# A change to a kernel

A Trainium2 kernel in raw Bass. Each change is traced through the code before it is run; then its result is given, and at the end why.

## The inputs

From the reference program:

~~~python
kernel_name = 'mk_hybrid_d1_jaxref_r4_d95e26'
~~~

The reference program's inputs, by name, type and shape:

~~~text
L0_attn_a_x: float32 [4, 1024, 256]
L0_attn_a_W1: float32 [256, 768]
L0_attn_a_b1: float32 [768]
L0_attn_a_Wp: float32 [256, 256]
L0_attn_a_bp: float32 [256]
L0_attn_b_Wq: float32 [256, 256]
L0_attn_b_Wk: float32 [256, 256]
L0_attn_b_Wv: float32 [256, 256]
L0_attn_b_Wo: float32 [256, 256]
L0_attn_b_last_k_init: float32 [63, 16, 16]
L0_attn_b_last_v_init: float32 [63, 16, 16]
L0_ffn_w_gate: int32 [768, 256]
L0_ffn_w_up: int32 [768, 256]
L0_ffn_w_down: int32 [256, 768]
~~~

## The kernel

This version passes the check below. Parts that the changes do not touch are left out, as marked.

~~~python
from contextlib import ExitStack
import numpy as np
import concourse.bass as bass
from concourse import mybir
P = 128
B, S, E = 4, 1024, 256
HEADS, DH = 16, 16
GROUPS, HG = 4, 4
W = 64
HIDDEN = 768
NT = S // P
HALF = S // 2
KPAD = W + S + W
# ... lines 14 to 17 left out
M_HID = HIDDEN // P
# ... lines 19 to 22 left out
RING = 3
V_FIRST = 3
ALU = mybir.AluOpType
ACT = mybir.ActivationFunctionType
AX = mybir.AxisListType
# ... lines 28 to 30 left out
I32 = mybir.dt.int32
class Plan:
    def __init__(self, causal):
        self.causal = causal
        self.vt = NT if causal else NT + 1
        self.n_j = NT if causal else NT + 1
        self.last = (3, 7) if causal else (4, 8)
        self.opens = (0, 0) if causal else (0, 4)
        self.a_units = [u for i in range(NT) for u in self.units(i, P * (i + 1) if causal else P + W)]
# ... lines 40 to 44 left out
        self.ring = [e for e in self.events if e[0] in "QATB"]
        kinds = ["MD" if e[0] in "MD" else e[0] for e in self.events]
        self.nth = {e: kinds[:n].count(kinds[n]) for n, e in enumerate(self.events)}
        self.slot = {e: (n + 2) % RING for n, e in enumerate(self.ring)}
        self.before = {e: self.ring[n - RING] if n >= RING else None for n, e in enumerate(self.ring)}
# ... lines 50 to 52 left out
    def a_width(self, i):
        return P * (i + 1) if self.causal else P + W
    def queries(self, j):
        if self.causal:
# ... lines 57 to 60 left out
    def order(self, lead):
        events = []
        pe = dve = act = 0.0
        free = [0.0] * RING
# ... lines 65 to 71 left out
        def early(kind, p, n):
            nonlocal pe, dve, act
            events.append((kind, p, n))
            if kind == "Q":
                pe = max(pe, free[-RING]) + 2.7
                act = max(act, pe) + 1.8
                dve = max(dve, act - 0.9) + 1.8
                free.append(act)
                stacked[p, n] = max(dve + 2.0, max(stacked.values(), default=0.0) - 2.0) + 8.5
            else:
                pe += 0.9
                act = max(act, pe) + 0.3
                dve = max(dve, act) + 0.35
        def flush(now, force=lambda e: False):
            nonlocal pe, dve, act
            while later:
# ... lines 88 to 94 left out
                if kind == "T":
                    pe = max(pe, at, free[-RING]) + 0.3
# ... lines 97 to 99 left out
                elif kind == "V":
                    pe = max(pe, at) + 0.0017 * self.b_width(k)
                    if k in self.last:
                        later.append((pe + 0.2, ("C" if g < GROUPS - 1 else "D", g, self.last.index(k))))
                elif kind == "C":
                    act = max(act, at) + 0.5
                    later.append((act + 2.8, ("R", g, k)))
                elif kind == "R":
                    dve = max(dve, at) + 0.15
                    later.append((dve + 2.8, ("M", g, k)))
                elif kind == "M":
                    dve = max(dve, at) + 1.2
                    later.append((dve + 0.1, ("H", g, k)))
                elif kind == "D":
                    dve = max(dve, at) + 4.6
                    later.append((dve + 0.1, ("H", g, k)))
                elif kind == "H":
                    act = max(act, at) + 0.5
                    later.append((act + 1.5, ("K", g, k)))
                elif kind == "K" and (g, k) == (GROUPS - 1, 0):
                    for t in range(4):
                        later.append((at + 3.0 + 0.9 * t, ("O", 0, t)))
# ... lines 122 to 131 stand in the diff
            gb, kb = divmod(b_next, self.n_b)
            start = max(pe, free[-RING])
            a_at = float("inf")
            if ga < GROUPS and (ga < 2 or (ga - 2) in rows_at):
                need = (ga // 2, 1 if self.a_units[ka][0] >= 4 else 0)
                a_at = max(start, stacked.get(need, float("inf")))
            can_b = gb < GROUPS and gb in rows_at and rows_at[gb] <= max(start, act)
            if fill and not can_b and a_at > pe + 0.3:
                early(*fill.pop(0))
                continue
# ... lines 142 to 147 left out
            if can_a and (not can_b or a_work < b_work + lead):
                i, _, heads, _ = self.a_units[ka]
                w = heads * self.a_width(i)
                pe = max(pe, free[-RING], a_at) + 0.05 + 0.12 * heads + 0.00042 * w
# ... lines 152 to 158 left out
            else:
                while b_next == 0 and fill:
                    early(*fill.pop(0))
# ... lines 162 to 166 left out
                pe = max(pe, free[-RING], rows_at[gb]) + 0.05 + 0.08 * heads + 0.00042 * w
# ... lines 168 to 172 left out
                if kb + 1 in self.b_upto:
                    later.append((act + (1.2 if self.causal else 0.1), ("V", gb, j)))
        flush(float("inf"))
        return max(pe, dve, act), events
PLANS = (Plan(True), Plan(False))
A_BASE = (0, GROUPS * PLANS[0].n_a)
B_BASE = (0, GROUPS * PLANS[0].n_b)
V_BASE = (0, GROUPS * PLANS[0].n_j)
A_ALL = A_BASE[1] + GROUPS * PLANS[1].n_a
B_ALL = B_BASE[1] + GROUPS * PLANS[1].n_b
V_ALL = V_BASE[1] + GROUPS * PLANS[1].n_j
# ... lines 184 to 191 stand in the diff
    img_gu = nc.dram_tensor("img_gu", [P, 6144], F32, kind="Internal").ap()
    ones_dram = nc.dram_tensor("ones_dram", [2, HEADS * KPAD], BF16, kind="Internal").ap()
    with ExitStack() as ctx:
        where = [16512]
        def region(size):
            at = where[0]
            where[0] += (size + 31) // 32 * 32
            assert where[0] <= nc.sbuf_usable_end, where[0]
            return at
        def at(name, address, shape, dt):
            return nc.alloc_sbuf_tensor_at(name, shape, dt, offset=address)
        def sb(name, shape, dt):
            n = int(np.prod(shape[1:])) * (2 if dt == BF16 else 4)
            return at(name, region(n), shape, dt)
        def sem(name):
            return ctx.enter_context(nc.semaphore(name))
        ring = ctx.enter_context(nc.psum_tensor("ring", [P, RING, 2, 512], F32))
        opsum = ctx.enter_context(nc.psum_tensor("opsum", [P, 2, 512], F32))
        X = sb("X", [P, NT, E], F32)
        r_xt = region(18432 + 12288)
        xt_hi = at("xt_hi", r_xt, [P, 2, KPAD], F32R)
        xt_lo = at("xt_lo", r_xt + 2 * KPAD * 4, [P, 2, KPAD], F32R)
# ... lines 214 to 224 left out
        raw_i = [at(f"raw_i{i}", r_z + 36864 * i, [P, 3072], I32) for i in range(2)]
        st_hi = [at(f"st_hi{i}", r_z + 36864 * i + 12288, [P, 3072], F32R) for i in range(2)]
        st_lo = [at(f"st_lo{i}", r_z + 36864 * i + 24576, [P, 3072], F32R) for i in range(2)]
# ... lines 228 to 231 left out
        gate = at("gate", r_p, [P, 2, HALF], F32)
        hid = at("hid", r_p + 4096, [P, 2, HALF], F32)
        xn = at("xn", r_p + 28672, [P, 4, E], F32)
        V = sb("V", [P, NT + 1, HEADS, DH, 2], F32)
# ... lines 236 to 239 left out
        w_dn_sb = sb("w_dn_sb", [P, M_HID, 512], F32R)
# ... lines 241 to 243 left out
        x_next = at("x_next", r_o, [P, NT, E], F32)
        ident = sb("ident", [P, P], F32)
        ident_b = sb("ident_b", [P, P], BF16)
        mask_a = [sb("mask_a0", [P, P], BF16), sb("mask_a1", [P, P + W], BF16)]
        mask_b = sb("mask_b", [P, P + W], BF16)
        peak = sb("peak", [P, 2, 32], F32)
        peak_b = sb("peak_b", [32, 2, P], BF16)
        bias_p = sb("bias_p", [P, E], F32)
        bias_qk = sb("bias_qk", [P, 4], F32)
        bias_q4 = sb("bias_q4", [P, 4], F32)
        v_pre = sb("v_pre", [W, E], F32)
        k_pre = sb("k_pre", [P, 2, 3, W], BF16)
        stats = sb("stats", [P, NT, 6], F32)
        mv = sb("mv", [P, NT, 2], F32)
        std = sb("std", [P, NT], F32)
        rstd = sb("rstd", [P, NT], F32)
# ... lines 260 to 265 stand in the diff
        ones_b = at("ones_b", r_p + 8192, [P, 2, 144], BF16)
        bv_col = at("bv_col", r_p + 9216, [P, 2], F32)
        bv_all = at("bv_all", r_p + 9344, [P, 2, P], F32)
        s_small = sem("small_loaded")
        s_raw = [sem("raw_loaded0"), sem("raw_loaded1")]
        s_split = sem("weights_split")
# ... lines 272 to 277 stand in the diff
        go_on = {n: sem(f"go_on_{n}") for n in ("pool", "dve", "act", "pe")}
        out_stored = sem("out_stored")
        x_free = sem("x_free")
        names = {}
        for n in ("x_in qkv_in wp_in gu_in ones_in kpads stats_done aggr_done std_done rstd_done xn_done "
                  "turned xhi_done xlo_done qk_ready qk_evac part_hi part_rest part_mid part_lo stack0 stack1 stack2 "
                  "v_ready v_half v_done masked direct a_ready a_max t_ready peak_hi peak_done peak_rows "
                  "b_ready exp_done pv_done o_copied sums_out0 sums_out1 rsum_done rsum_back0 rsum_back1 "
                  "bcast_done on_f on_hi_done on_lo_done packed0 packed1 x_bias proj_ready res_half res_done "
                  "gu_ready gate_done hid_done h_hi_done h_lo_done table_in").split():
            names[n] = sem(n)
        (x_in, qkv_in, wp_in, gu_in, ones_in, kpads, stats_done, aggr_done, std_done, rstd_done, xn_done,
         turned, xhi_done, xlo_done, qk_ready, qk_evac, part_hi, part_rest, part_mid, part_lo, stack0, stack1, stack2,
         v_ready, v_half, v_done, masked, direct, a_ready, a_max, t_ready, peak_hi, peak_done, peak_rows,
         b_ready, exp_done, pv_done, o_copied, sums_out0, sums_out1, rsum_done, rsum_back0, rsum_back1,
         bcast_done, on_f, on_hi_done, on_lo_done, packed0, packed1, x_bias, proj_ready, res_half, res_done,
         gu_ready, gate_done, hid_done, h_hi_done, h_lo_done, table_in) = names.values()
# ... lines 295 to 298 left out
        totals = {
            x_in: 16, qkv_in: 32, wp_in: 32, gu_in: 64, ones_in: 32, kpads: 2,
            stats_done: 4 * NT, aggr_done: 4 * NT, std_done: 8, rstd_done: 8, xn_done: 4 * NT,
            turned: 8, xhi_done: 8, xlo_done: 8,
# ... lines 303 to 309 left out
            proj_ready: 4 * NT, res_half: 4 * NT, res_done: 4 * NT,
            gu_ready: 24, gate_done: 24, hid_done: 24, h_hi_done: 24, h_lo_done: 24, table_in: 8,
        }
        assert set(totals) == set(names.values())
        first = {x_in: 16, qkv_in: 16, stats_done: NT, aggr_done: NT, std_done: 2, rstd_done: 2, xn_done: NT,
                 turned: 2, xhi_done: 2, xlo_done: 2}
        counted = range(min(s.num for s in totals), max(s.num for s in totals) + 1)
        assert len(counted) == len(totals)
        weights = [(att_a, 2 * 768, False), (att_b, 2 * 768, False), (w_dn, M_HID * 256, True),
# ... lines 319 to 324 left out
        def flat(slot):
            return ring[:, slot, :, :].rearrange("p a c -> p (a c)")
        def heads_of(slot, unit, width):
            return flat(slot).rearrange("p (h c) -> p h c", c=unit[3])[:, 0:unit[2], 0:width]
        def part_of(n):
# ... lines 330 to 332 left out
            return k_part[:, heads, :, cols(h)]
        def proj_bank(t):
            return (ring[:, 2, 0, :], ring[:, 2, 1, :], opsum[:, 0, :])[t % 3]
        def normed(g):
            return osb if g == GROUPS - 1 else onf
        def cols(h):
            return slice(W + HALF * h, W + HALF * h + HALF)
        @block.gpsimd
        def _(pool):
            pool.memset(ident[:], 0.0).then_inc(s_pool, 1)
            pool.memset(mask_f[:], MASKED).then_inc(s_pool, 1)
            pool.wait_ge(s_pool, 1)
            pool.affine_select(out=ident[:], in_=ident[:], compare_op=ALU.not_equal, fill=1.0, base=0,
                               pattern=[[-1, P]], channel_multiplier=1).then_inc(s_pool, 1)
            pool.wait_ge(s_pool, 3)
            pool.affine_select(out=mask_f[:, 0, 0:P], in_=mask_f[:, 0, 0:P], compare_op=ALU.is_gt, fill=0.0,
                               base=0, pattern=[[1, P]], channel_multiplier=-1).then_inc(s_pool, 1)
            for n, lo in ((1, 1), (2, 0)):
                m = mask_f[:, n, :]
                pool.affine_select(out=m, in_=m, compare_op=ALU.is_gt, fill=0.0, base=lo,
                                   pattern=[[-1, P + W]], channel_multiplier=1).then_inc(s_pool, 1)
            pool.wait_ge(s_pool, 6)
            for n, lo in ((1, 1), (2, 0)):
                m = mask_f[:, n, :]
                pool.affine_select(out=m, in_=m, compare_op=ALU.is_ge, fill=MASKED, base=lo + W - 1,
                                   pattern=[[-1, P + W]], channel_multiplier=1).then_inc(s_pool, 1)
            pool.memset(ones_b[:], 1.0).then_inc(s_pool, 1)
            pool.memset(table[:], 0.0).then_inc(s_pool, 1)
            for t in (xt_hi, xt_lo):
                for c in (0, W + S):
                    pool.memset(t[:, :, c:c + W].bitcast(F32), 0.0).then_inc(s_pool, 1)
            pool.memset(V[:], 1.0).then_inc(s_pool, 1)
# ... lines 365 to 370 left out
            with pool.Fori(0, B):
                for a in range(2):
# ... lines 373 to 377 left out
                    if a == 0:
                        pool.wait_ge(x_free, 1)
                        pool.tensor_tensor(X[:], x_next[:], bias_p[:, None, :].to_broadcast([P, NT, E]),
# ... lines 381 to 385 left out
                    for e in plan.events:
# ... lines 387 to 392 left out
                        elif a == 0 and kind == "B" and k + 1 in plan.b_upto:
# ... lines 394 to 401 left out
                    for k in range(12):
# ... lines 403 to 405 left out
                        pool.tensor_tensor(h_lo[:, m, c], hid[:, k % 2, :], h_hi[:, m, c].bitcast(F32),
# ... lines 407 to 409 left out
        def _(dve):
            for n, (_, width, ints) in enumerate(weights):
# ... lines 412 to 415 left out
                if ints:
                    dve.tensor_copy(raw[i][:, 0:width], raw_i[i][:, 0:width]).then_inc(s_split, 1)
                    dve.wait_ge(s_split, 3 * n + 1)
                else:
                    dve.engine_nop().then_inc(s_split, 1)
                if n == 2:
                    src = raw[i][:, 0:width].rearrange("p (m c) -> p m c", m=M_HID)
                    hi, lo = w_dn_sb[:, :, 0:256], w_dn_sb[:, :, 256:512]
                else:
                    src, hi, lo = raw[i][:, 0:width], st_hi[i][:, 0:width], st_lo[i][:, 0:width]
                dve.tensor_copy(hi, src).then_inc(s_split, 1)
                dve.wait_ge(s_split, 3 * n + 2)
                dve.tensor_tensor(lo, src, hi.bitcast(F32), ALU.subtract).then_inc(s_split, 1)
# ... lines 429 to 434 stand in the diff
            dve.tensor_copy(mask_a[1][:], mask_f[:, 1, :]).then_inc(s_split, 1)
            dve.tensor_copy(mask_b[:], mask_f[:, 2, :]).then_inc(s_split, 1)
            for m in range(4):
                dve.tensor_scalar(bias_q4[:, m:m + 1], bias_qk[:, m:m + 1], (QSCALE, 1.0)[m % 2], None,
                                  ALU.mult).then_inc(s_split, 1)
            done = 3 * len(weights) + 8
            dve.tensor_copy(k_pre[:, :, 0, :], k_raw[:]).then_inc(s_split, 1)
            for n in range(2):
                dve.wait_ge(s_split, done + 1)
                src = k_raw[:] if n == 0 else k_res[:, :, 0, :]
                dve.tensor_tensor(k_res[:, :, n, :], src, k_pre[:, :, n, :], ALU.subtract).then_inc(s_split, 1)
                dve.wait_ge(s_split, done + 2)
                dve.tensor_copy(k_pre[:, :, n + 1, :], k_res[:, :, n, :]).then_inc(s_split, 1)
                done += 2
            dve.wait_ge(s_split, done + 1)
            dve.wait_ge(s_bias, 2)
            dve.tensor_tensor(bias_p[:], bias_p[:], ring[:, 0, 0, 0:E], ALU.add).then_inc(s_bias, 1)
# ... lines 452 to 456 left out
            def stats_of(n, t):
                src = x_next if n == 3 else X
                if n < 3:
                    dve.wait_ge(res_done, NT * n + t + 1)
                dve.bn_stats(stats[:, t, :], src[:, t, :]).then_inc(stats_done, 1)
                dve.wait_ge(stats_done, NT * (n % 4) + t + 1)
                dve.bn_aggr(mv[:, t, :], stats[:, t, :]).then_inc(aggr_done, 1)
            def scale(n, h, base):
                src = x_next if n == 3 else X
                dve.wait_ge(std_done, 2 * base + h + 1)
                dve.reciprocal(rstd[:, 4 * h:4 * h + 4], std[:, 4 * h:4 * h + 4]).then_inc(rstd_done, 1)
                dve.wait_ge(rstd_done, 2 * base + h + 1)
                if 2 * base + h:
                    dve.wait_ge(turned, 2 * base + h)
                for t in range(4 * h, 4 * h + 4):
                    dve.tensor_scalar(xn[:, t % 4, :], src[:, t, :], mv[:, t, 0:1], rstd[:, t:t + 1],
                                      ALU.subtract, ALU.mult).then_inc(xn_done, 1)
            def second_part(h, base):
                dve.wait_ge(xhi_done, 2 * base + h + 1)
                dve.tensor_tensor(xt_lo[:, :, cols(h)], ring[:, h, :, :], xt_hi[:, :, cols(h)].bitcast(F32),
                                  ALU.subtract).then_inc(xlo_done, 1)
            def residual(n, t, psum):
                dve.wait_ge(proj_ready, NT * n + t + 1)
                dve.tensor_tensor(X[:, t, :], X[:, t, :], psum[:, 0:E], ALU.add).then_inc(res_half, 1)
                dve.wait_ge(res_half, NT * n + t + 1)
                dve.tensor_tensor(X[:, t, :], X[:, t, :], psum[:, E:2 * E], ALU.add).then_inc(res_done, 1)
# ... lines 483 to 497 left out
            def attention(a):
                plan = PLANS[a]
                for e in plan.events:
# ... lines 501 to 503 left out
                    elif kind == "Q":
# ... lines 505 to 508 left out
                    elif kind == "A":
                        i, h, heads, _ = unit = plan.a_units[k]
                        dve.wait_ge(a_ready, A_BASE[a] + g * plan.n_a + k + 1)
                        dve.tensor_reduce(peak[:, g % 2, :].rearrange("p (h i) -> p h i", i=NT)[:, h:h + heads, i],
                                          heads_of(plan.slot[e], unit, plan.a_width(i)),
                                          AX.X, ALU.max).then_inc(a_max, 1)
                    elif kind == "T":
# ... lines 516 to 519 left out
                        src = ring[0:32, plan.slot[e], 0, 0:P]
                        dve.tensor_scalar(peak_b[:, 0, :], src, -1.0, None, ALU.mult).then_inc(peak_hi, 1)
                        dve.wait_ge(peak_hi, n + 1)
                        dve.scalar_tensor_tensor(out=peak_b[:, 1, :], in0=src, scalar=-1.0,
                                                 in1=peak_b[:, 0, :], op0=ALU.mult,
                                                 op1=ALU.subtract).then_inc(peak_done, 1)
                    elif kind == "R":
                        dve.wait_ge(sums_out[k], 16 * ((GROUPS - 1) * a + g + 1))
                        dve.reciprocal(rsum[:, k, :], sums[:, k, :]).then_inc(rsum_done, 1)
                    elif kind == "M":
# ... lines 530 to 532 left out
                        dve.tensor_tensor(onf[:, k, :], osb[:, k, :], onf[:, k, :], ALU.mult).then_inc(on_f, 1)
                    elif kind == "D":
                        dve.wait_ge(pv_done, V_BASE[a] + plan.n_j * g + plan.last[k] + 1)
# ... lines 536 to 540 left out
                        dve.tensor_tensor(osb[:, k, :], opsum[:, k, :], osb[:, k, :], ALU.mult).then_inc(on_f, 1)
                    elif kind == "O":
# ... lines 543 to 545 left out
                        stats_of(2 * a, k)
                scale(2 * a, 0, 2 * a)
                for t in range(4, NT):
                    residual(2 * a, t, proj_bank(t))
                    stats_of(2 * a, t)
                    if t == 5:
                        second_part(0, 2 * a)
                scale(2 * a, 1, 2 * a)
            def ffn(a):
                n = 2 * a + 1
                for k in range(12):
# ... lines 557 to 563 stand in the diff
                        second_part(1, 2 * a)
                    if k >= 9:
                        residual(n, k - 9, opsum[:, (k - 9) % 2, :])
                        if a == 0:
                            stats_of(n, k - 9)
                    if a == 1 and k >= 8:
                        if k == 8:
                            dve.wait_ge(x_in, 16)
                        stats_of(n, 2 * (k - 8))
                        stats_of(n, 2 * (k - 8) + 1)
                residual(n, 3, opsum[:, 1, :])
                if a == 0:
                    stats_of(n, 3)
                scale(n, 0, n)
                residual(n, 4, opsum[:, 0, :])
                if a == 0:
                    stats_of(n, 4)
                    second_part(0, n)
                    for t in range(5, NT):
                        residual(n, t, opsum[:, t % 2, :])
                        stats_of(n, t)
                    scale(n, 1, n)
                else:
                    second_part(0, n)
                    scale(n, 1, n)
                    residual(n, 5, opsum[:, 1, :])
                    second_part(1, n)
                    for t in range(6, NT):
                        residual(n, t, opsum[:, t % 2, :])
            dve.wait_ge(x_in, 16)
            for t in range(NT):
                dve.bn_stats(stats[:, t, :], x_next[:, t, :]).then_inc(stats_done, 1)
                dve.wait_ge(stats_done, t + 1)
                dve.bn_aggr(mv[:, t, :], stats[:, t, :]).then_inc(aggr_done, 1)
# ... lines 598 to 601 left out
            with dve.Fori(0, B):
                for a in range(2):
                    attention(a)
                    ffn(a)
                end_batch(dve, go_on["dve"])
        @block.scalar
        def _(act):
            act.wait_ge(s_dve, 1)
            def root(h, base):
                act.wait_ge(aggr_done, NT * base + 4 * h + 4)
                act.activation(std[:, 4 * h:4 * h + 4], mv[:, 4 * h:4 * h + 4, 1], ACT.Sqrt,
                               bias=EPS).then_inc(std_done, 1)
            def first_of_turned(h, base):
                act.wait_ge(turned, 2 * base + h + 1)
                act.activation(xt_hi[:, :, cols(h)], ring[:, h, :, :], ACT.Copy).then_inc(xhi_done, 1)
# ... lines 617 to 627 left out
            def attention(a):
                plan = PLANS[a]
                for e in plan.events:
# ... lines 631 to 633 left out
                    elif kind == "Q":
                        for which in range(2):
# ... lines 636 to 641 left out
                            act.activation(t32[:, n % 2, :], ring[:, plan.slot[e], which, :], ACT.Identity,
# ... lines 643 to 647 left out
                        if a == 1 and (g, k) == (0, 0):
                            first_of_turned(1, 1)
                        if (g, k) == (1, 1):
                            load_table(ACT.Exp, 4 * a)
                    elif kind == "B":
# ... lines 653 to 663 left out
                    elif kind == "C":
                        act.wait_ge(pv_done, V_BASE[a] + plan.n_j * g + plan.last[k] + 1)
                        if g:
                            act.wait_ge(on_f, NORMED * a + plan.nth["M", g - 1, k] + 1)
                        elif a == 0:
# ... lines 669 to 672 left out
                    elif kind == "H":
                        mult = ("D" if g == GROUPS - 1 else "M", g, k)
                        act.wait_ge(on_f, NORMED * a + plan.nth[mult] + 1)
# ... lines 676 to 678 left out
                load_table(ACT.Sqrt, 4 * a + 1)
                root(0, 2 * a)
                first_of_turned(0, 2 * a)
                root(1, 2 * a)
                load_table(ACT.Silu, 4 * a + 2)
            def ffn(a):
                n = 2 * a + 1
                def first_part(k):
                    n, m = divmod(k, M_HID)
                    act.wait_ge(hid_done, 12 * a + k + 1)
# ... lines 689 to 701 stand in the diff
                load_table(ACT.Sqrt, 4 * a + 3)
                root(0, n)
                first_of_turned(0, n)
                root(1, n)
                if a == 1:
                    first_of_turned(1, n)
            for h in range(2):
                root(h, 0)
            for h in range(2):
                first_of_turned(h, 0)
            end_batch(act, go_on["act"])
            with act.Fori(0, B):
                for a in range(2):
                    attention(a)
                    ffn(a)
                end_batch(act, go_on["act"])
        @block.tensor
        def _(pe):
            pe.wait_ge(s_raw[1], 32)
            pe.wait_ge(s_bias, 1)
            for k in range(2):
# ... lines 723 to 728 stand in the diff
                    pe.wait_ge(xn_done, NT * base + 4 * h + tt + 1)
                    for k in range(2):
                        last = pe.transpose(ring[:, h, k, P * tt:P * tt + P], xn[:, tt, P * k:P * k + P],
                                            ident[:])
                last.then_inc(turned, 1)
            def qk(a, e):
                _, p, n = e
                if a == 1:
                    pe.wait_ge(xlo_done, 2 + n + 1)
                for which in range(2):
                    m = 2 * p + which
                    dst = ring[:, PLANS[a].slot[e], which, :]
                    for k in range(2):
                        hi = w_qkv[:, 512 * k + P * m:512 * k + P * m + P]
                        lo = w_qkv[:, 1024 + 512 * k + P * m:1024 + 512 * k + P * m + P]
                        pe.matmul(dst, hi, xt_hi[:, k, cols(n)], start=(k == 0), stop=False)
                        pe.matmul(dst, hi, xt_lo[:, k, cols(n)], start=False, stop=False)
                        last = pe.matmul(dst, lo, xt_hi[:, k, cols(n)], start=False, stop=(k == 1))
                    last.then_inc(qk_ready, 1)
            def value(a, t):
# ... lines 749 to 751 left out
                dst = opsum[:, t % 2, :]
                for k in range(2):
                    wv = w_qkv[:, 2048 + 512 * k:2048 + 512 * k + 512]
                    pe.matmul(dst, xt_hi[:, k, c:c + P], wv, start=(k == 0), stop=False)
                    last = pe.matmul(dst[:, 0:E], xt_lo[:, k, c:c + P], wv[:, 0:E], start=False, stop=(k == 1))
                last.then_inc(v_ready, 1)
            def project(a, t):
# ... lines 759 to 762 left out
                if t >= 3:
                    pe.wait_ge(res_done, 2 * NT * a + t - 2)
                dst = proj_bank(t)
                for k in range(2):
                    pe.matmul(dst, on_hi[:, k, P * t:P * t + P], wp_sb[:, k, :], start=(k == 0), stop=False)
                    last = pe.matmul(dst[:, 0:E], on_lo[:, k, P * t:P * t + P], wp_sb[:, k, 0:E],
                                     start=False, stop=(k == 1))
                last.then_inc(proj_ready, 1)
            def attention(a):
# ... lines 772 to 776 left out
                def slot_free(e):
                    if plan.before[e]:
                        kind, g, k = plan.before[e]
# ... lines 780 to 784 left out
                def masks(slot, unit, width, mask):
                    _, _, heads, per = unit
                    w = mask.shape[-1]
                    together = 2 if per == 256 else 1
                    for n in range(0, heads, together):
                        dst = flat(slot)[:, per * n:per * (n + together)]
                        dst = dst.rearrange("p (h c) -> p h c", h=together)[:, :, width - w:width]
                        last = pe.matmul(dst, ident_b[:], mask[:, None, :].to_broadcast([P, together, w]),
                                         start=False, stop=True, skip_group_check=True)
                    return last
                for e in plan.events:
                    kind, g, k = e
                    if kind == "P":
# ... lines 798 to 804 stand in the diff
                            turn(1, 1)
                    elif kind == "A":
                        i, h0, heads, per = unit = plan.a_units[k]
                        if g == 0 and k == 0:
                            pe.wait_ge(stack_in[0], 192 * (a + 1))
                        if g == 0 and i == 4 and h0 == 0:
                            pe.wait_ge(stack_in[1], 192 * (a + 1))
                        if g == 2 and k == 0:
                            pe.wait_ge(stack_in[2], 192 * (a + 1))
                        slot_free(e)
# ... lines 815 to 824 left out
                    elif kind == "T":
                        slot_free(e)
                        pe.wait_ge(a_max, A_BASE[a] + plan.n_a * (g + 1))
                        pe.transpose(ring[0:32, plan.slot[e], 0, 0:P], peak[:, g % 2, :],
                                     ident[:]).then_inc(t_ready, 1)
                    elif kind == "B":
# ... lines 831 to 839 left out
                        for n in range(heads):
                            kk = k_st[:, HG * g + h0 + n, first_key:first_key + P]
                            for c in range(0, w, 512):
                                d = min(512, w - c)
                                last = pe.matmul(flat(plan.slot[e])[:, per * n + c:per * n + c + d], kk,
# ... lines 845 to 847 left out
                        if a == 1:
                            first = q0 - (P * j - W)
                            last = masks(plan.slot[e], unit, w, mask_b[:, first:first + w])
                        last.then_inc(b_ready, 1)
                    elif kind == "V":
# ... lines 853 to 862 left out
                        for bank in range(2):
# ... lines 864 to 866 left out
                            opens, closes = k == plan.opens[bank], k == plan.last[bank]
                            if opens and g > 0:
                                pe.wait_ge(o_copied, COPIED * a + 2 * (g - 1) + bank + 1)
                            for h in range(HG):
                                last = pe.matmul(opsum[32 * h:32 * h + 32, bank, c0 - 512 * bank:c1 - 512 * bank],
                                                 V[:, k, HG * g + h, :, :].rearrange("p d o -> p (d o)"),
                                                 probs[:, jj % 2, h, c0 - q0:c1 - q0],
                                                 start=opens, stop=closes, skip_group_check=True)
                        last.then_inc(pv_done, 1)
                    elif kind == "O":
                        project(a, k)
                for t in range(4, NT):
# ... lines 879 to 903 stand in the diff
                    if t >= 2:
                        pe.wait_ge(res_done, NT * n + t - 1)
                    dst = opsum[:, t % 2, :]
                    for m in range(M_HID):
                        pe.matmul(dst, h_hi[:, m, P * t:P * t + P], w_dn_sb[:, m, :], start=(m == 0), stop=False)
                        last = pe.matmul(dst[:, 0:E], h_lo[:, m, P * t:P * t + P], w_dn_sb[:, m, 0:E],
                                         start=False, stop=(m == M_HID - 1))
                    last.then_inc(proj_ready, 1)
                pe.wait_ge(gu_in, 32 * (a + 1))
                for k in range(12):
                    gate_up(k)
                    if k == 1:
                        turn(1, 2 * a)
                    if k >= 9:
                        down(k - 9)
                down(3)
# ... lines 920 to 937 stand in the diff
            x_rows = x.rearrange("b (t p) e -> b p t e", p=P)
            out_rows = out.rearrange("b (t p) e -> b p t e", p=P)
            for dst, src in ((bias_qk[:], b_qk), (bv_col[:], b_v),
                             (bias_p[:], b_p.partition_broadcast(P)), (v_pre[:], v_init),
                             (k_raw[:, 0, :], k_init[0:P, :]), (k_raw[:, 1, :], k_init[P:2 * P, :])):
                sp.dma_start(dst, src).then_inc(s_small, 16)
            sp.dma_start(x_next[:], x_rows[0]).then_inc(x_in, 16)
            def store(n):
                i = n % 2
                sp.wait_ge(s_split, 3 * n + 3)
                hi, lo = st_hi[i][:].bitcast(F32), st_lo[i][:].bitcast(F32)
                if n < 2:
                    qk = img_qkv[n][:, 0:2048].rearrange("p (s k c) -> p s k c", s=2, k=2)
                    v = img_qkv[n][:, 2048:3072].rearrange("p (k s c) -> p s k c", s=2, k=2)
                    for s, t in enumerate((hi, lo)):
# ... lines 953 to 955 left out
                elif n in (3, 4):
                    dst = img_wp[n - 3].rearrange("p (g s c) -> p s g c", g=2, s=2)
                    for s, t in enumerate((hi, lo)):
                        src = t[:, 0:512].rearrange("p (g c) -> p g c", g=2)
                        for k in range(2):
                            sp.dma_start(dst[:, s, k], src[:, k]).then_inc(s_img[i], 16)
                elif n == 5:
                    for s, t in enumerate((hi, lo)):
# ... lines 964 to 967 left out
            for n, (src, width, ints) in enumerate(weights):
                i = n % 2
                if n >= 2:
                    sp.wait_ge(s_split, 3 * (n - 2) + 3)
                if n == 5:
                    sp.wait_ge(s_bias, 2)
                sp.dma_start((raw_i if ints else raw)[i][:, 0:width], src).then_inc(s_raw[i], 16)
                if n >= 1:
                    store(n - 1)
            store(len(weights) - 1)
            sp.wait_ge(s_pool, 10)
            for r in range(2):
                sp.dma_start(ones_dram[r:r + 1, :].rearrange("o (a c) -> (o a) c", c=288),
# ... lines 981 to 986 stand in the diff
                sp.wait_ge(arrived, 4)
                sp.sem_clear(counted)
                sp.sem_clear(arrived)
                for go in go_on.values():
                    sp.sem_inc(go, 1)
            def load_qkv(a):
                sp.dma_start(w_qkv[:].bitcast(F32), img_qkv[a]).then_inc(qkv_in, 16)
            def load_gu(a, part, groups):
                sp.wait_ge(b_ready, B_BASE[a] + groups * PLANS[a].n_b)
                sp.dma_start(w_gu_sb[:, part, :, :].rearrange("p k c -> p (k c)").bitcast(F32),
                             img_gu[:, 3072 * part:3072 * part + 3072]).then_inc(gu_in, 16)
            def attention(a):
                plan = PLANS[a]
                if a == 1:
                    sp.wait_ge(proj_ready, 2 * NT)
# ... lines 1002 to 1005 left out
                def stack(which, heads, half, part):
                    n = 8 * a + 4 * heads + 2 * (1 if half is None else half) + which
                    sp.wait_ge((part_hi, part_mid, part_lo)[part], n + 1)
                    lo, hi = (0, S) if half is None else (HALF * half, HALF * half + HALF)
                    at_heads = slice(8 * heads, 8 * heads + 8)
                    for blk in range(6):
# ... lines 1012 to 1014 left out
                        if which == 0:
                            dst, src = q_st[rows, at_heads, lo:hi], q_part[:, heads, part, lo:hi]
                        else:
                            c = slice(W + lo - (W if a == 1 and lo == 0 else 0),
                                      W + hi + (W if a == 1 and hi == S else 0))
                            dst, src = k_st[rows, at_heads, c], k_part[:, heads, part, c]
                        sp.dma_start(dst, src).then_inc(stack_in[2 if heads else half], 16)
# ... lines 1022 to 1025 left out
                for e in plan.events:
# ... lines 1027 to 1032 left out
                    elif kind == "C":
                        sp.wait_ge(o_copied, COPIED * a + plan.nth[e] + 1)
                        sp.dma_start(sums[:, k, :], osb[1:P:32, k, :]).then_inc(sums_out[k], 16)
                    elif kind == "R":
# ... lines 1037 to 1040 left out
                    elif kind == "K":
# ... lines 1042 to 1044 left out
                        for dst, src in ((on_hi, o_hi), (on_lo, normed(g))):
                            sp.dma_start(dst[rows, g // 2, c].bitcast(F32),
                                         src[0:P:2, k, :].bitcast(F32)).then_inc(packed[k], 16)
                    elif e == ("B", 2, 1):
                        load_gu(a, 0, 2)
                    elif e == ("B", 3, 1) and a == 0:
# ... lines 1051 to 1054 left out
            next_batch(first)
            sp.sem_inc(out_stored, 32)
            with sp.Fori(0, B) as b:
                sp.wait_ge(out_stored, 32)
                sp.sem_clear(out_stored)
                sp.sem_inc(x_free, 1)
                for a in range(2):
                    attention(a)
                    if a == 1:
                        for k in range(2):
                            sp.wait_ge(packed[k], 256)
# ... lines 1066 to 1075 stand in the diff
           L0_ffn_w_down):
    import concourse.bacc as bacc
    from concourse.bass_utils import run_bass_kernel_spmd
    def halves(w):
        w = np.asarray(w).reshape(-1, 2, 8, DH).transpose(0, 1, 3, 2)
        return w.reshape(w.shape[0], 2, P)
    def rows(w):
        w = np.asarray(w)
        return np.ascontiguousarray(w.reshape(-1, P, w.shape[1]).transpose(1, 0, 2).reshape(P, -1))
    def qkv(q, k, v):
# ... lines 1086 to 1112 left out
    for name, a in data.items():
# ... lines 1114 to 1120 left out
~~~

## The check

Each version is built for the chip and then run in the instruction-level simulator with its race detector on. The run must end, and the outputs must be finite and agree with the reference within bounds. A version can fail by a data race, a semaphore race, a deadlock, NaN or inf, wrong values, a read of memory that it has not written, or a refusal by the build. The simulator fills memory that was never written with NaN and refuses most reads of bytes that still belong to an earlier tile. The race detector takes semaphore waits and drains, with what follows from them, as order. Queue order serves between TensorE's matmuls and transposes, except in the row-tile case below; on another engine it does not order a compute instruction's write after an earlier compute instruction's read, whatever the distance. It also counts as data races, when nothing orders them, two engines on one PSUM bank and 32-partition quadrant, reads included; two matmuls from different row tiles of one tiling mode into one bank and quadrant; and two Pool instructions in which different Q7 cores both read or both write the same 16 partitions, the cores being counted from each operand's start partition. A wait on an engine's compute instruction covers its earlier compute instructions. Most reads of SBUF or PSUM bytes last written under another tensor's name are refused, padding included.

## Change 1, to the kernel above

~~~diff
--- before.py
+++ after.py
@@ -122,10 +122,13 @@
                 elif kind == "O":
                     pe = max(pe, at) + 0.9
                     dve = max(dve, pe) + 1.1
+        after = 2 if self.causal else 0
         early("Q", 0, 0)
-        for t in range(V_FIRST):
+        for t in range(V_FIRST - after):
             early("P", 0, t)
         early("Q", 0, 1)
+        for t in range(V_FIRST - after, V_FIRST):
+            early("P", 0, t)
         fill = [("Q", 1, 0), ("Q", 1, 1)] + [("P", 0, t) for t in range(V_FIRST, self.vt)]
         while a_next < GROUPS * self.n_a or b_next < GROUPS * self.n_b:
             ga, ka = divmod(a_next, self.n_a)
@@ -184,8 +187,7 @@
 VT = (NT, NT + 1)
 VT_BASE = (0, NT)
 COPIED, NORMED = 2 * GROUPS - 2, 2 * GROUPS
-def gu_slot(k):
-    return 2 * k % RING
+GU_SLOT = (0, 2, 0, 2, 1, 0, 2, 1, 0, 2, 1, 0)
 def layers_kernel(nc, x, att_a, att_b, b_qk, b_v, wp_a, wp_b, b_p, w_gu, w_dn, k_init, v_init, out):
     img_qkv = [nc.dram_tensor(f"img_qkv{a}", [P, 3072], F32, kind="Internal").ap() for a in range(2)]
     img_wp = [nc.dram_tensor(f"img_wp{a}", [P, 1024], F32, kind="Internal").ap() for a in range(2)]
@@ -260,6 +262,8 @@
         sums = sb("sums", [P, 2, 16], F32)
         rsum = sb("rsum", [P, 2, 16], F32)
         table = sb("table", [P, 9], F32)
+        second = sb("second", [P, 3], F32)
+        wide = sb("wide", [1, 1], I32)
         k_raw = at("k_raw", r_p, [P, 2, W], F32)
         k_res = at("k_res", r_p + 1024, [P, 2, 2, W], F32)
         mask_f = at("mask_f", r_p + 4096, [P, 3, P + W], F32)
@@ -272,6 +276,7 @@
         s_img = [sem("image_stored0"), sem("image_stored1")]
         s_pool = sem("pool_setup")
         s_bias = sem("value_bias_projected")
+        s_wide = sem("second_part_of_gate_and_up")
         s_dve = sem("dve_setup")
         s_ones = sem("ones_stored")
         arrived = sem("engines_arrived")
@@ -429,6 +434,18 @@
                 if n == 0:
                     dve.wait_ge(s_small, 16 * 6)
                     dve.tensor_copy(bv_all[:], bv_col[:, :, None].to_broadcast([P, 2, P])).then_inc(s_bias, 1)
+            second_lo = st_lo[1][:].bitcast(F32)
+            dve.wait_ge(s_split, 3 * len(weights))
+            dve.tensor_reduce(second[:, 0:1], second_lo, AX.X, ALU.max).then_inc(s_wide, 1)
+            dve.tensor_reduce(second[:, 1:2], second_lo, AX.X, ALU.min).then_inc(s_wide, 1)
+            dve.wait_ge(s_wide, 2)
+            dve.scalar_tensor_tensor(out=second[:, 2:3], in0=second[:, 1:2], scalar=-1.0, in1=second[:, 0:1],
+                                     op0=ALU.mult, op1=ALU.max).then_inc(s_wide, 1)
+            dve.wait_ge(s_wide, 4)
+            dve.tensor_reduce(second[0:1, 0:1], ring[0:1, 0, 1, 0:P], AX.X, ALU.max).then_inc(s_wide, 1)
+            dve.wait_ge(s_wide, 5)
+            dve.tensor_scalar(wide[:], second[0:1, 0:1], 0.0, None, ALU.is_gt).then_inc(s_wide, 1)
+            dve.wait_ge(s_wide, 6)
             dve.wait_ge(s_pool, 15)
             dve.tensor_copy(ident_b[:], ident[:]).then_inc(s_split, 1)
             dve.tensor_copy(mask_a[0][:], mask_f[:, 0, 0:P]).then_inc(s_split, 1)
@@ -557,7 +574,7 @@
                     dve.wait_ge(gate_done, 12 * a + k + 1)
                     if k >= 2:
                         dve.wait_ge(h_lo_done, 12 * a + k - 1)
-                    dve.scalar_tensor_tensor(out=hid[:, k % 2, :], in0=ring[:, gu_slot(k), 1, :],
+                    dve.scalar_tensor_tensor(out=hid[:, k % 2, :], in0=ring[:, GU_SLOT[k], 1, :],
                                              scalar=DEQUANT * DEQUANT, in1=gate[:, k % 2, :],
                                              op0=ALU.mult, op1=ALU.mult).then_inc(hid_done, 1)
                     if k == 1:
@@ -689,13 +706,13 @@
                     act.activation(h_hi[:, m, HALF * n:HALF * n + HALF], hid[:, k % 2, :],
                                    ACT.Copy).then_inc(h_hi_done, 1)
                 for k in range(12):
+                    if k == 2:
+                        first_of_turned(1, 2 * a)
                     act.wait_ge(gu_ready, 12 * a + k + 1)
                     if k >= 2:
                         act.wait_ge(hid_done, 12 * a + k - 1)
-                    act.activation(gate[:, k % 2, :], ring[:, gu_slot(k), 0, :], ACT.Silu,
+                    act.activation(gate[:, k % 2, :], ring[:, GU_SLOT[k], 0, :], ACT.Silu,
                                    scale=DEQUANT).then_inc(gate_done, 1)
-                    if k == 1:
-                        first_of_turned(1, 2 * a)
                     if k:
                         first_part(k - 1)
                 first_part(11)
@@ -723,6 +740,8 @@
                 last = pe.matmul(ring[:, 0, 0, 0:E], bv_all[:, k, :], raw[1][:, E * k:E * k + E],
                                  start=(k == 0), stop=(k == 1))
             last.then_inc(s_bias, 1)
+            pe.wait_ge(s_wide, 3)
+            pe.transpose(ring[0:1, 0, 1, 0:P], second[:, 2:3], ident[:]).then_inc(s_wide, 1)
             pe.wait_ge(s_dve, 1)
             def turn(h, base):
                 for tt in range(4):
@@ -798,7 +817,7 @@
                         value(a, k)
                     elif kind == "Q":
                         if a == 1 and (g, k) == (0, 0):
-                            pe.wait_ge(hid_done, 11)
+                            pe.wait_ge(hid_done, 10)
                         slot_free(e)
                         qk(a, e)
                         if a == 1 and (g, k) == (0, 0):
@@ -879,25 +898,28 @@
                     project(a, t)
                     if t == 5:
                         turn(0, 2 * a)
-            def ffn(a):
+            def ffn(a, wide_weights):
                 n = 2 * a + 1
                 def gate_up(k):
                     h, m = divmod(k, M_HID)
                     pe.wait_ge(xlo_done, 4 * a + h + 1)
-                    if k == 1:
+                    before = [n for n in range(k) if GU_SLOT[n] == GU_SLOT[k]]
+                    if before:
+                        pe.wait_ge(hid_done, 12 * a + before[-1] + 1)
+                    elif GU_SLOT[k] == 2:
                         pe.wait_ge(res_done, 2 * NT * a + NT)
-                    if k == 2:
+                    elif GU_SLOT[k] == 1:
                         pe.wait_ge(xlo_done, 4 * a + 2)
-                    if k >= RING:
-                        pe.wait_ge(hid_done, 12 * a + k - 2)
                     for u in range(2):
-                        dst = ring[:, gu_slot(k), u, :]
+                        dst = ring[:, GU_SLOT[k], u, :]
                         f = HIDDEN * u + P * m
                         for kk in range(2):
                             hi, lo = w_gu_sb[:, 0, kk, f:f + P], w_gu_sb[:, 1, kk, f:f + P]
                             pe.matmul(dst, hi, xt_hi[:, kk, cols(h)], start=(kk == 0), stop=False)
-                            pe.matmul(dst, hi, xt_lo[:, kk, cols(h)], start=False, stop=False)
-                            last = pe.matmul(dst, lo, xt_hi[:, kk, cols(h)], start=False, stop=(kk == 1))
+                            last = pe.matmul(dst, hi, xt_lo[:, kk, cols(h)], start=False,
+                                             stop=(kk == 1 and not wide_weights))
+                            if wide_weights:
+                                last = pe.matmul(dst, lo, xt_hi[:, kk, cols(h)], start=False, stop=(kk == 1))
                     last.then_inc(gu_ready, 1)
                 def down(t):
                     pe.wait_ge(h_lo_done, 12 * a + M_HID * (t // 4 + 1))
@@ -920,18 +942,21 @@
                 for t in range(4, NT):
                     down(t)
                     if t == 4:
-                        pe.wait_ge(hid_done, 12 * a + 10)
+                        pe.wait_ge(hid_done, 12 * a + 12)
                         turn(0, n)
                     if t == 5 and a == 1:
-                        pe.wait_ge(hid_done, 12 * a + 12)
                         turn(1, n)
             for h in range(2):
                 turn(h, 0)
             end_batch(pe, go_on["pe"])
+            has_second = pe.value_load(wide[0:1, 0:1], min_val=0, max_val=1)
             with pe.Fori(0, B):
                 for a in range(2):
                     attention(a)
-                    ffn(a)
+                    with pe.If(has_second > 0):
+                        ffn(a, True)
+                    with pe.Else():
+                        ffn(a, False)
                 end_batch(pe, go_on["pe"])
         @block.sync
         def _(sp):
@@ -981,6 +1006,8 @@
                              ones_b[0:64, :, :].rearrange("p a c -> p (a c)")).then_inc(s_ones, 8 * 2)
             sp.wait_ge(s_ones, 32)
             sp.wait_ge(s_dve, 1)
+            late = (stats_done, aggr_done, std_done, rstd_done, xn_done, turned, xhi_done, xlo_done,
+                    proj_ready, res_half, res_done)
             def next_batch(reached):
                 for s, n in reached.items():
                     sp.wait_ge(s, n)
@@ -1066,10 +1093,13 @@
                         sp.dma_start(x_next[:], x_rows[(b + 1) % B]).then_inc(x_in, 16)
                     sp.wait_ge(proj_ready, 2 * NT * a + NT)
                     load_qkv(1 - a)
-                for h in range(2):
-                    sp.wait_ge(res_done, 3 * NT + 4 * (h + 1))
-                    sp.dma_start(out_rows[b, :, 4 * h:4 * h + 4], X[:, 4 * h:4 * h + 4, :]).then_inc(out_stored, 16)
-                next_batch(totals)
+                for s, n in totals.items():
+                    if s not in late:
+                        sp.wait_ge(s, n)
+                sp.wait_ge(res_done, 3 * NT + 4)
+                sp.dma_start(out_rows[b, :, 0:4], X[:, 0:4, :]).then_inc(out_stored, 16)
+                next_batch({s: totals[s] for s in late})
+                sp.dma_start(out_rows[b, :, 4:NT], X[:, 4:NT, :]).then_inc(out_stored, 16)
             sp.wait_ge(out_stored, 32)
 def kernel(L0_attn_a_x, L0_attn_a_W1, L0_attn_a_b1, L0_attn_a_Wp, L0_attn_a_bp, L0_attn_b_Wq, L0_attn_b_Wk,
            L0_attn_b_Wv, L0_attn_b_Wo, L0_attn_b_last_k_init, L0_attn_b_last_v_init, L0_ffn_w_gate, L0_ffn_w_up,
~~~

### Trace

1. Hunks in order.
- `order`: with `after = 2` on the causal plan, the early events are Q(0,0), P0, Q(0,1), P1, P2. The other plan keeps Q, P0, P1, P2, Q.
- `GU_SLOT` replaces `gu_slot(k)`. It chooses the `ring` slot (two banks each) of the twelve gate/up products.
- New SBUF tensors `second` [P,3] F32 and `wide` [1,1] I32, and a new semaphore `s_wide`.
- DVE setup: max and min of `st_lo[1]`, the larger magnitude, a reduce of a PSUM row, and a comparison into `wide`.
- DVE and ACT in `ffn` read through `GU_SLOT`. ACT moves `first_of_turned(1, 2a)` from the middle of k = 1 to the head of k = 2.
- PE setup: wait `s_wide` 3, then transpose `second[:, 2:3]` through `ident` into `ring[0:1, 0, 1, 0:P]`.
- PE in `attention(1)`: the `hid_done` wait goes from 11 to 10. `gate_up` gets new waits and an optional third matmul. The wait before `turn(0, n)` becomes 12.
- PE: `value_load` of `wide`, and `If`/`Else` around `ffn`.
- SP: the end-of-batch waits are split, and the second half of `out` is stored after `next_batch`.

2. Event order. Does Q(0,1) before P1 change a slot or a count? Ring events are only "QATB", so the first two Q keep slots 2 and 0. P events still run 0, 1, 2 and stay ahead of every B through `while b_next == 0 and fill`. For a = 0 both halves of `xt_hi` and `xt_lo` are complete before the batch (`xlo_done: 2` in `first`, 8 in the totals). The simulated times may reorder A and B events, but every engine walks the same `plan.events`. The P waits are left out; nothing printed breaks.

3. Gate/up slots, PE side, a = 0.
- k=0, slot 0: `xlo_done` ≥ 1, so the turned half 0 has been read.
- k=1, slot 2: `res_done` ≥ 8, so the projection banks have been read.
- k=2, slot 0: `hid_done` ≥ 1. k=3, slot 2: `hid_done` ≥ 2.
- k=4, slot 1: `xlo_done` ≥ 2, after DVE has read the turned half 1.
- k=5 (slot 0) waits 3, k=6 (slot 2) waits 4, k=7 (slot 1) waits 5, k=8 (slot 0) waits 6, k=9 (slot 2) waits 7, k=10 (slot 1) waits 8, k=11 (slot 0) waits 9.

DVE's hid step waits `gate_done` k+1, so `hid_done` covers both ACT's read of bank 0 and DVE's read of bank 1. Each reuse is ordered.

4. Does the moved `first_of_turned` make a cycle? PE does gate_up(0), gate_up(1), turn(1). ACT does gate 0, gate 1, first_part(0), then waits `turned` 4a+2. DVE does hid 0, hid 1, then `second_part(1)`, which waits `xhi_done`. first_part(0) needs only hid 0. gate_up(2) and gate_up(3) need hid 0 and hid 1. Gate 2 comes after the ACT copy, and gate_up(4) after `second_part`. No cycle.

5. Tail of `ffn`. `turn(0, n)` writes slot 0, last used at k = 11, and `hid_done` 12a+12 covers it. Slot 1 was last used at k = 10, which the same wait covers, also for `turn(1,1)` in attention(1). The first Q of plan 1 takes slot (0+2)%3 = 2, last used at k = 9, which is `hid_done` 10. DVE reaches hid 11 before the residuals that depend on down(3), so the larger wait closes no loop.

6. SP end of batch. Can the late store of X[4:8] meet a new write of X? Pool writes X only after `x_free`, raised after `out_stored` ≥ 32 in the next trip. `next_batch` waits `res_done` 32 first, so the data is final. `out_stored` is outside `totals`, so the clear does not touch it. Closed.

7. DVE's part of the new setup. `weights` has six entries by the `store` branches, so n = 5 leaves its low part in `st_lo[1]`. Its width is 2·1536 = 3072, the whole tensor. `s_split` ≥ 18 covers the last subtract. The two reduces give `s_wide` 2, the combine 3, PE 4, the row reduce 5 and the comparison 6, each with a wait between. SP's concurrent store only reads `st_lo[1]`.

8. The transpose's operands. Input [128,1] F32, identity [128,128] F32, output [1,128] F32 in one bank: legal shapes. The bank is slot 0 bank 1, while the bias product lies in slot 0 bank 0, so no other engine is there. `second[:, 2:3]` is ordered by `s_wide` ≥ 3.

9. Who orders `ident`? Pool writes it with `pool.memset(ident[:], 0.0)` and the `affine_select` after it, which take part in `s_pool`. PE's waits before the new transpose are all printed: `s_raw[1]` 32, `s_bias` 1, `s_wide` 3. `pe.wait_ge(s_dve, 1)` stands after the transpose. The first matmuls use only `bv_all` and `raw[1]`, not `ident`.

10. Does one of those three waits carry Pool's order indirectly?
- `s_raw[1]` comes from SP loads. SP waits there on `s_split` and `s_bias`; its `s_pool` 10 wait comes after `store(len(weights) - 1)`.
- `s_bias` 1 comes from DVE's `bv_all` copy after `s_small`, or from PE itself.
- `s_wide` 3 comes from DVE after `s_split` 18. DVE's printed Pool wait, `dve.wait_ge(s_pool, 15)`, follows the whole new block. Lines 412 to 415, at the head of DVE's loop, are left out. They have room for the slot index and the load and store waits, and nothing printed needs Pool that early.

So no printed chain leads from Pool's writes of `ident` to PE's read. Pool probably finishes microseconds earlier, but the Trainium skill's overview says engines run in parallel and synchronize only through semaphores. The pair is unordered on every schedule.

11. Remaining places. `value_load` reads `wide` after `s_dve` 1, which DVE raises after `s_wide` 6: ordered. Both branches increment `gu_ready` once per k. With a zero low part, leaving out the third matmul is exact.

12. Weighing. Slots, counts, branch and stores close. The one open access is the setup transpose reading `ident` before PE has any wait that covers Pool. It occurs in setup, ahead of any loop, so it would be met first, as a Pool write against a PE read. The residual doubt is the hidden head of the DVE loop. The forecast is a data race.

Verdict before the run: it fails with a data race (chance of passing: 15 in 100).

### Result

The version failed with a data race.

~~~text
RaceCondition: Single-core race (core 0)
READ(ident_83) without proper synchronization with prior op WRITE(ident_83) which is Pool instruction #8, but this READ is only synchronized with Pool instructions through #4.
Prior Instruction I-116 :  PL TensorScalarAffineSelect out=[dt.float32@ident_83_set:[[128, 128], [1, 128]]] in=[R[Pool_val_1065353216_117], dt.float32@ident_83_set:[[128, 128], [1, 128]]] base=0 pattern=[[-1, 128]] channel_multiplier=1 compare_op=AluOpType.not_equal fill_value=nan  update:S[pool_setup]++1
Current Instruction I-2113 :  PE Matmult wait:S[second_part_of_gate_and_up]>=3 out=[dt.float32@ring_set+512:[[3072, 1], [1, 128]]] in=[dt.float32@ident_83_set:[[128, 128], [1, 128]], dt.float32@second_102_set+2:[[3, 128], [1, 1]]] start_tensor_calc=True stop_tensor_calc=True is_transpose=True tile_size=(128, 32) tile_position=(0, 0)  update:S[second_part_of_gate_and_up]++1
~~~

## Trying a fix

Steps 9 and 10 found this: I-2113, the new transpose, reads `ident` with only `s_raw[1]` 32, `s_bias` 1 and `s_wide` 3 behind it, unordered with Pool's `affine_select`, I-116. PE needs that write's own count: memsets give `s_pool` 1 and 2, the select gives 3, and Pool itself waits for 3 before going on.

~~~diff
--- before.py
+++ after.py
@@ -741,4 +741,5 @@
                                  start=(k == 0), stop=(k == 1))
             last.then_inc(s_bias, 1)
+            pe.wait_ge(s_pool, 3)
             pe.wait_ge(s_wide, 3)
             pe.transpose(ring[0:1, 0, 1, 0:P], second[:, 2:3], ident[:]).then_inc(s_wide, 1)
~~~

`s_pool` 3 needs both memsets and the select on `ident`, so the transpose reads finished data. Every later increment follows Pool's own wait for 3, so the new wait brings no semaphore race, and nothing printed makes Pool wait for PE before that point, so no deadlock. The remaining risk is a fault hidden behind this early stop, in the branch, the new slots or the late store; the trace closes those on the printed lines. Chance of passing: 85 in 100.

The patched version passed the check.

The run confirms that a wait for `s_pool` 3 orders the transpose behind Pool's select, and that no other fault stops this check; the patched version was not run on a chip. It cures the fault. The three counted increments are the least that cover the select, and all that is given up is PE's freedom to start the transpose before them. The branch, the slots and the split store passed together and were not tested alone.

## Why change 1 failed

The deciding rule, in the Trainium skill's overview, is that engines synchronize only through semaphores; the check takes semaphore waits and drains, with what follows from them, as order. Before the change, the first use of `ident` on PE stood behind `pe.wait_ge(s_dve, 1)`. The DVE increment is not printed, but it likely follows `dve.wait_ge(s_pool, 15)`.

On a chip nothing orders the pair either. Pool probably finishes long before the weight loads and splits do, so whether a run would actually be harmed is unclear (not run).

The trace in hindsight. The forecast was right, by the true cause. Steps 9 and 10 decided it. Step 10 is false in "or from PE itself": PE's increment of `s_bias` follows its own wait for 1, so only DVE's `bv_all` copy can meet that wait. Step 7's six weights and width 3072 rest partly on left-out lines. Step 10's view of the hidden head of the DVE loop was a guess; the message settles that no order with Pool through #8 reached PE by it. The patched version settles that the slots, the branch and the split stores, taken together, clear this check. No second fault showed.

To carry over. When an instruction is added to an engine's setup ahead of its old setup wait, check each operand, constants such as the identity included, for a wait that covers the write it reads, whichever engine made it.
